# A change to a kernel

A Trainium2 kernel in raw Bass. Each change is traced through the code before it is run; then its result is given, and at the end why.

## The inputs

From the reference program:

~~~python
kernel_name = 'mk_decoder_preln_d1_seqx_r4_f80cf7'
~~~

The reference program's inputs, by name, type and shape:

~~~text
x: float32 [4, 512, 256]
ctx_1024: float32 [4, 512, 256]
L0_attn_w_qkv: float32 [256, 3072]
L0_attn_w_out: float32 [1024, 256]
L0_ffn_w_router: float32 [256, 8]
L0_ffn_w1: float32 [8, 256, 512]
L0_ffn_w3: float32 [8, 256, 512]
L0_ffn_w2: float32 [8, 512, 256]
L0_ffn_sw1: float32 [256, 512]
L0_ffn_sw3: float32 [256, 512]
L0_ffn_sw2: float32 [512, 256]
~~~

## The kernel

This version passes the check below. Parts that the changes do not touch are left out, as marked.

~~~python
from contextlib import ExitStack
import concourse.bass as bass
import concourse.mybir as mybir
from concourse.alu_op_type import AluOpType as ALU
F32 = mybir.dt.float32
BF16 = mybir.dt.bfloat16
U32 = mybir.dt.uint32
I32 = mybir.dt.int32
ACT = mybir.ActivationFunctionType
AXX = mybir.AxisListType.X
P = 128
B, S, D = 4, 512, 256
T = B * S
NT = T // P
QT = S // P
DC = D // P
H = 16
DH = 64
HP = H * DH // P
W = 64
KW = W + P
XD = D // H
XS = 6 * XD
HG = 4
NG = H // HG
NE = 8
F = 512
FC = F // P
TOP = 2
MT = (TOP * T + NE * (P - 1)) // P
assert MT % 2 == 1
SLOTS = MT * P
# ... lines 33 to 35 left out
RING = (4, 5, 7)
def decoder_layer(nc, x, ctx, w_qkv, w_out, w_router, w1, w3, w2, sw1, sw3, sw2, out):
    with ExitStack() as es:
        def sb(name, shape, dt=F32):
            return es.enter_context(nc.sbuf_tensor(name, shape, dt))
        def sem(name):
            return es.enter_context(nc.semaphore(name))
        ps = es.enter_context(nc.psum_tensor("ps", [P, 8, 512], F32))
        xs = sb("xs", [P, NT, D])
        xn = sb("xn", [P, NT, D])
        xnT = sb("xnT", [P, DC, T])
# ... lines 47 to 50 left out
        ident = sb("ident", [P, P])
        ident_b = sb("ident_b", [P, P], BF16)
        mask = sb("mask", [P, 2, KW], BF16)
        WREG = NE * DC * F
        region_a = sb("region_a", [P, 2 * WREG])
        region_b = sb("region_b", [P, 19200])
        def planner(region):
            at = [0]
# ... lines 59 to 71 left out
        wqkv = view(DC, 3, P)
        wo = view(D)
        qa = view(2, S)
        qb = view(2, S)
        kt = view(2, W + S)
        vv = view(2, QT, P)
        pr = region_a[:, 8192:8192 + 4096].rearrange("p (i t h k) -> p i t h k", i=2, t=QT, h=2)
        prT = view(2, QT, KW)
        oT = view(S)
        nmax = sb("nmax", [P, 2, 2 * QT])
# ... lines 82 to 84 left out
        cs = view(NT, D)
        qp = view(H, S, dt=BF16)
        kp = view(H, S, dt=BF16)
        vp = view(QT, H, 32)
        view_split = planner(region_b)
        view_split(3 * NT * D + 2048)
        part = view_split(2, 3, S, dt=BF16)
        rest = view_split(2, S)
        ex = view(2, HG, S)
        xoT = view(S)
        xnm = sb("xnm", [P, 2, HG, QT])
        xm2 = sb("xm2", [P, 2, 2, HG, QT], BF16)
        xmT = sb("xmT", [2 * HG, S], BF16)
        xr = sb("xr", [P, QT, HG])
        xo = sb("xo", [P, QT, HG, XD])
        view = planner(region_a)
        w1s = view(NE, DC * F)
        w3s = view(NE, DC * F)
        view = planner(region_b)
        w2s = view(NE, FC * D)
        wa = view(DC, F)
        wb = view(DC, F)
        wc = view(FC, D)
# ... lines 108 to 114 stand in the diff
        wr = sb("wr", [P, DC, NE])
        lmax = sb("lmax", [P, NT])
        lg = sb("lg", [P, NT, NE])
        top = sb("top", [P, NT, 8])
        tix = sb("tix", [P, NT, 8], U32)
        tixf = sb("tixf", [P, NT, TOP])
        gsum = sb("gsum", [P, NT])
        gate = sb("gate", [P, NT, TOP])
        iota8 = sb("iota8", [P, NE])
        iota_mt = sb("iota_mt", [1, MT])
        hot = sb("hot", [P, TOP, NT, NE])
        sel = sb("sel", [P, NT, NE])
        before = sb("before", [P, P])
# ... lines 128 to 133 left out
        slot_f = sb("slot_f", [P, TOP, NT])
        slot = sb("slot", [P, TOP, NT], U32)
# ... lines 136 to 138 left out
        zrow = sb("zrow", [P, D])
        xsort = nc.dram_tensor("xsort", (SLOTS, D), F32, kind="Internal").ap()
        ysort = nc.dram_tensor("ysort", (SLOTS, D), F32, kind="Internal").ap()
        scr_q = nc.dram_tensor("scr_q", (H, 3, XD, T), BF16, kind="Internal").ap()
        scr_k = nc.dram_tensor("scr_k", (H, 3, XD, T), BF16, kind="Internal").ap()
        x_loaded = [sem(f"x_loaded{b}") for b in range(B)]
        c_loaded = sem("c_loaded")
        stats_ready, mv_ready, var_ready, std_ready = sem("stats_ready"), sem("mv_ready"), sem("var_ready"), sem("std_ready")
        rstd_ready, xn_ready = sem("rstd_ready"), sem("xn_ready")
        turned, xnT_ready = sem("turned"), sem("xnT_ready")
        zeroed, consts_ready = sem("zeroed"), sem("consts_ready")
        hi_ready, rest1_ready, mid_ready, parts_ready = sem("hi_ready"), sem("rest1_ready"), sem("mid_ready"), sem("parts_ready")
        parts_stored = [sem("parts_stored0"), sem("parts_stored1")]
        wqkv_loaded, wo_loaded = sem("wqkv_loaded"), sem("wo_loaded")
        q_filled, k_filled, v_filled = sem("q_filled"), sem("k_filled"), sem("v_filled")
        q_ready, k_ready, v_ready = sem("q_ready"), sem("k_ready"), sem("v_ready")
        scores_filled, max_ready, exp_done = sem("scores_filled"), sem("max_ready"), sem("exp_done")
        rinv_ready, probs_ready = sem("rinv_ready"), sem("probs_ready")
        prT_filled, prT_ready = sem("prT_filled"), sem("prT_ready")
        oT_filled, oT_ready, y_filled = sem("oT_filled"), sem("oT_ready"), sem("y_filled")
        x1_ready = sem("x1_ready")
        split_loaded = [sem(f"split_loaded{g}") for g in range(NG)]
        vp_ready = sem("vp_ready")
        xs_filled = sem("xs_filled")
        nmax_ready, part1_ready, m2_ready = sem("nmax_ready"), sem("part1_ready"), sem("m2_ready")
        m2T_filled, m2T_ready, m_loaded = sem("m2T_filled"), sem("m2T_ready"), sem("m_loaded")
        st_filled, ex_ready, pv_done = sem("st_filled"), sem("ex_ready"), sem("pv_done")
        xoT_ready, xoN_filled, xr_ready, xo_ready, x2_ready = sem("xoT_ready"), sem("xoN_filled"), sem("xr_ready"), sem("xo_ready"), sem("x2_ready")
        wr_loaded, logits_filled, route = sem("wr_loaded"), sem("logits_filled"), sem("route")
        e_ready, exp_e_ready, counts_filled, sel_ready = sem("e_ready"), sem("exp_e_ready"), sem("counts_filled"), sem("sel_ready")
        owner_ready, slots_ready, xsort_zeroed, xsorted = sem("owner_ready"), sem("slots_ready"), sem("xsort_zeroed"), sem("xsorted")
        w13_loaded, w2_loaded, shared_loaded = sem("w13_loaded"), sem("w2_loaded"), sem("shared_loaded")
        h_filled, silu_ready, h_ready = sem("h_filled"), sem("silu_ready"), sem("h_ready")
        e_filled, e_added, x3_stored = sem("e_filled"), sem("e_added"), sem("x3_stored")
        rows_loaded = [sem("rows_loaded0"), sem("rows_loaded1")]
        rowsT_filled, rowsT_ready, g13_filled, g_ready = sem("rowsT_filled"), sem("rowsT_ready"), sem("g13_filled"), sem("g_ready")
# ... lines 175 to 181 stand in the diff
        wqkv_in = w_qkv.rearrange("(c p) (s h n) -> c p s h n", p=P, s=3, h=HP)
        wo_in = w_out.rearrange("(h p) n -> h p n", p=P)
        w1_in, w3_in = (w.rearrange("e (c p) f -> e p c f", p=P) for w in (w1, w3))
        w2_in = w2.rearrange("e (c p) d -> p e c d", p=P)
        xsort_t, ysort_t = (r.rearrange("(j p) d -> j p d", p=P) for r in (xsort, ysort))
        sw1_in, sw3_in, sw2_in = (w.rearrange("(c p) f -> p c f", p=P) for w in (sw1, sw3, sw2))
        def ln_vector(dve, n, x_waits):
            for t in range(NT):
                for s, v in x_waits(t):
                    dve.wait_ge(s, v)
                nc.vector.bn_stats(stats[:, t, :], xs[:, t, :]).then_inc(stats_ready, 1)
            dve.wait_ge(stats_ready, NT * (n + 1))
            for t in range(NT):
                nc.vector.bn_aggr(mv[:, t, :], stats[:, t, :]).then_inc(mv_ready, 1)
            dve.wait_ge(mv_ready, NT * (n + 1))
            nc.vector.tensor_scalar(rstd[:, :], mv[:, :, 1], EPS, None, ALU.add).then_inc(var_ready, 1)
            dve.wait_ge(std_ready, n + 1)
            nc.vector.reciprocal(rstd[:, :], std[:, :]).then_inc(rstd_ready, 1)
            dve.wait_ge(rstd_ready, n + 1)
            for t in range(NT):
                nc.vector.tensor_scalar(xn[:, t, :], xs[:, t, :], mv[:, t, 0:1], rstd[:, t:t + 1],
                                        ALU.subtract, ALU.mult).then_inc(xn_ready, 1)
        def ln_scalar(act, n):
            act.wait_ge(var_ready, n + 1)
            nc.scalar.activation(std[:, :], rstd[:, :], ACT.Sqrt).then_inc(std_ready, 1)
        def turn(pe, src, b, c, bank, done):
# ... lines 208 to 230 stand in the diff
                step(2 * i + 2, 0, not last, i)
            two(0)
            with eng.Fori(1, MT // 2 - 1) as i:
                two(i)
            two(MT // 2 - 1, last=True)
        block = es.enter_context(nc.Block())
        @block.sync
        def _(sp):
            for b in range(B):
                sp.dma_start(xs[:, QT * b:QT * (b + 1), :], x_in[b]).then_inc(x_loaded[b], 16)
            for c in range(DC):
                sp.dma_start(wqkv[:, c, :, :], wqkv_in[c, :, :, 0, :]).then_inc(wqkv_loaded, 16)
            sp.dma_start(wo[:, :], wo_in[0]).then_inc(wo_loaded, 16)
            sp.dma_start(cs[:, :, :], c_in).then_inc(c_loaded, 16)
            def store_parts(scr, n0):
                for n in range(B * DC):
                    b, c = n // DC, n % DC
                    sp.wait_ge(parts_ready, n0 + n + 1)
                    for i in range(3):
                        sp.dma_start(scr[c * 8:(c + 1) * 8, i, :, b * S:(b + 1) * S], part[:, n % 2, i, :]).then_inc(parts_stored[n % 2], 16)
            sp.wait_ge(zeroed, 1)
# ... lines 252 to 263 stand in the diff
            def load_split(b, g):
                hs = slice(HG * g, HG * (g + 1))
                ts = bass.ds(b * S, S)
                for rows, parts, scr, dst in ((0, (0, 1, 2), scr_q, qp), (3 * XD, (0, 1), scr_q, qp), (5 * XD, (0,), scr_q, qp)):
                    n = XD * len(parts)
                    src = scr.rearrange("h i d t -> (i d) h t")[0:n, hs, ts]
                    sp.dma_start(dst[rows:rows + n, hs, :], src).then_inc(split_loaded[g], 16)
                for seg, i in enumerate((0, 0, 0, 1, 1, 2)):
                    src = scr_k[hs, i, :, ts].rearrange("h d t -> d h t")
                    sp.dma_start(kp[XD * seg:XD * (seg + 1), hs, :], src).then_inc(split_loaded[g], 16)
            def load_max(n, g):
                sp.wait_ge(m2T_ready, n + 1)
                for i in range(2):
                    sp.dma_start(qp[XS + i:XS + i + 1, HG * g:HG * (g + 1), :], xmT[HG * i:HG * (i + 1), :]).then_inc(m_loaded, 16)
            def load_w13(e, which):
                dst, src = ((w1s, w1_in), (w3s, w3_in))[which]
                sp.dma_start(dst[:, bass.ds(e, 1), :].rearrange("p e (c f) -> p (e c) f", c=DC), src[e]).then_inc(w13_loaded, 16)
# ... lines 281 to 283 left out
            with sp.Fori(0, B - 1) as b:
                for g in range(NG):
                    n = b * NG + g
                    load_max(n + 1, (g + 1) % NG)
                    sp.wait_ge(st_filled, 16 * (n + 1))
# ... lines 289 to 295 left out
            sp.dma_start(wr[:, :, :], w_router.rearrange("(c p) e -> p c e", p=P)).then_inc(wr_loaded, 16)
            sp.wait_ge(x2_ready, B * NG)
            for dst, src in ((wa, sw1_in), (wb, sw3_in), (wc, sw2_in)):
                sp.dma_start(dst, src).then_inc(shared_loaded, 16)
            for e in range(NE):
                sp.dma_start(w2s[:, e, :].rearrange("p (c d) -> p c d", c=FC), w2_in[:, e]).then_inc(w2_loaded, 16)
            def load_rows(j, par):
                sp.dma_start(xg[:, par, :], xsort_t[j]).then_inc(rows_loaded[par], 16)
            def store_rows(j, par):
                sp.wait_ge(yrow_ready, j + 1)
                sp.dma_start(ysort_t[j], yrow[:, par, :]).then_inc(y_stored[par], 16)
            sp.wait_ge(xsorted, 16 * TOP * NT)
            load_rows(0, 0)
            load_rows(1, 1)
            sp.wait_ge(rowsT_filled, 1)
            load_rows(2, 0)
            with sp.Fori(0, (MT - 3) // 2) as i:
                for k in range(2):
                    j = 2 * i + k
                    sp.wait_ge(rowsT_filled, j + 2)
                    load_rows(j + 3, (k + 1) % 2)
                    store_rows(j, k)
# ... lines 318 to 324 stand in the diff
        def _(pool):
            nc.gpsimd.memset(zrow[:], 0.0).then_inc(zeroed, 1)
            nc.gpsimd.memset(ident[:], 0.0).then_inc(zeroed, 1)
            nc.gpsimd.memset(mask[:], 0.0).then_inc(zeroed, 1)
            nc.gpsimd.iota(iota8[:], [[1, NE]], base=0, channel_multiplier=0,
                           allow_small_or_imprecise_dtypes=True).then_inc(consts_ready, 1)
            nc.gpsimd.memset(qa[:], 0.0).then_inc(consts_ready, 1)
            nc.gpsimd.memset(qb[:], 0.0).then_inc(consts_ready, 1)
            nc.gpsimd.memset(kt[:], 0.0).then_inc(consts_ready, 1)
            nc.gpsimd.memset(pr[:, :, :, :, 0:W], 0.0).then_inc(consts_ready, 1)
            nc.gpsimd.memset(vp[:], 0.0).then_inc(zeroed, 1)
            pool.wait_ge(zeroed, 4)
            nc.gpsimd.memset(kp[XS:XS + 2, :, :], 1.0).then_inc(consts_ready, 1)
            pool.wait_ge(consts_ready, 6)
            nc.gpsimd.memset(vp[:, :, :, XD:XD + 1], 1.0).then_inc(consts_ready, 1)
            nc.gpsimd.affine_select(out=ident[:], in_=ident[:], compare_op=ALU.not_equal, fill=1.0, base=0,
                                    pattern=[[-1, P]], channel_multiplier=1).then_inc(zeroed, 1)
            for v in range(2):
                nc.gpsimd.affine_select(out=mask[:, v, :], in_=mask[:, v, :], compare_op=ALU.is_ge, fill=MASKED,
                                        base=W, pattern=[[-1, KW]], channel_multiplier=1).then_inc(zeroed, 1)
            pool.wait_ge(zeroed, 7)
            nc.gpsimd.tensor_copy(ident_b[:], ident[:]).then_inc(consts_ready, 1)
            for v in range(2):
                nc.gpsimd.affine_select(out=mask[:, v, :], in_=mask[:, v, :], compare_op=ALU.is_ge, fill=MASKED,
                                        base=-1, pattern=[[1, KW]], channel_multiplier=-1).then_inc(zeroed, 1)
            pool.wait_ge(zeroed, 9)
            nc.gpsimd.memset(mask[:, 0, 0:W], MASKED).then_inc(consts_ready, 1)
# ... lines 352 to 358 left out
            nc.gpsimd.affine_select(out=before[:], in_=before[:], compare_op=ALU.is_gt, fill=0.0, base=0,
                                    pattern=[[1, P]], channel_multiplier=-1).then_inc(consts_ready, 1)
            with pool.Fori(0, HP) as hp:
                for b in range(B):
                    n = hp * B + b
                    pool.wait_ge(rinv_ready, n + 1)
                    for t in range(QT):
                        cur = pr[:, b % 2, t, :, W:]
                        inv = rinv[:, b % 2, 2 * t:2 * t + 2].unsqueeze(2).to_broadcast([P, 2, KW])
                        nc.gpsimd.tensor_tensor(cur, cur, inv, ALU.mult).then_inc(probs_ready, 1)
            pool.wait_ge(c_loaded, 16)
            def values(b):
                src = cs[:, bass.ds(b * QT, QT), :].rearrange("p t (h d) -> p t h d", h=H)
                for t in range(QT):
                    nc.gpsimd.tensor_copy(vp[:, t, :, 0:XD], src[:, t]).then_inc(vp_ready, 1)
            values(0)
            with pool.Fori(1, B) as b:
# ... lines 376 to 380 left out
            for t in range(NT):
                for i in range(TOP):
                    nc.gpsimd.indirect_dma_start(out=xsort, out_offset=bass.IndirectOffsetOnAxis(ap=slot[:, i, t:t + 1], axis=0),
                                                 in_=xn[:, t, :], in_offset=None).then_inc(xsorted, 16)
            pool.wait_ge(y_stored[0], 16 * ((MT + 1) // 2))
            pool.wait_ge(y_stored[1], 16 * (MT // 2))
# ... lines 387 to 396 stand in the diff
            for n in range(B * DC):
                b, c = n // DC, n % DC
                act.wait_ge(turned, n + 1)
                nc.scalar.activation(xnT[:, c, b * S:(b + 1) * S], ps[:, n, :], ACT.Copy).then_inc(xnT_ready, 1)
            def split_scalar(n0, turned0, scale):
                for n in range(B * DC):
                    act.wait_ge(turned, turned0 + n + 1)
                    if n0 + n >= 2:
                        act.wait_ge(parts_stored[n % 2], 48 * ((n0 + n) // 2))
                    nc.scalar.activation(part[:, n % 2, 0, :], ps[:, n, :], ACT.Copy, scale=scale).then_inc(hi_ready, 1)
                    act.wait_ge(rest1_ready, n0 + n + 1)
# ... lines 408 to 415 stand in the diff
                                             bias=nmax[:, b % 2, j:j + 1],
# ... lines 417 to 423 stand in the diff
                act.wait_ge(oT_filled, n + 1)
# ... lines 425 to 442 stand in the diff
                act.wait_ge(m2T_filled, n + 1)
                if not isinstance(n, int) or n >= 1:
                    act.wait_ge(m_loaded, 32 * n)
                nc.scalar.activation(xmT[:, :], ps[0:2 * HG, 7, 0:S // 2].bitcast(BF16), ACT.Copy).then_inc(m2T_ready, 1)
            copy_mT(0)
            def cross_group(n, more):
                for u in range(16):
# ... lines 450 to 454 left out
                    if u == 7 and more:
# ... lines 456 to 458 left out
            with act.Fori(0, B - 1) as b:
# ... lines 460 to 464 left out
            for n in range(B * DC):
                b, c = n // DC, n % DC
                act.wait_ge(turned, 3 * B * DC + n + 1)
                nc.scalar.activation(xnT[:, c, b * S:(b + 1) * S], ps[:, n, :], ACT.Copy).then_inc(xnT_ready, 1)
# ... lines 469 to 479 left out
            def copy_rowsT(j, par):
                act.wait_ge(rowsT_filled, j + 1)
                nc.scalar.activation(xgT[:, par, :, :].rearrange("p c t -> p (c t)"), ps[:, 4, 0:D], ACT.Copy).then_inc(rowsT_ready, 1)
# ... lines 483 to 485 left out
            def copy_y(j, par, i):
# ... lines 487 to 489 left out
                nc.scalar.activation(yrow[:, par, :], ps[:, 6 + par, 0:D], ACT.Copy).then_inc(yrow_ready, 1)
# ... lines 491 to 493 left out
            slot_steps(act, lambda j, par, more, i: (copy_rowsT(j + 1, 1 - par) if more else None, silu_rows(j, par), copy_y(j - 1, 1 - par, i)))
# ... lines 495 to 498 left out
        def _(dve):
            ln_vector(dve, 0, lambda t: [(x_loaded[t // QT], 16)])
            def split_vector(n0, scale):
                for n in range(B * DC):
                    dve.wait_ge(hi_ready, n0 + n + 1)
                    nc.vector.scalar_tensor_tensor(rest[:, n % 2, :], ps[:, n, :], scale, part[:, n % 2, 0, :],
                                                   ALU.mult, ALU.subtract).then_inc(rest1_ready, 1)
                    dve.wait_ge(mid_ready, n0 + n + 1)
# ... lines 507 to 559 stand in the diff
                    h, q2 = u // 2, u % 2
                    dve.wait_ge(xs_filled, 8 * n + u + 1)
                    nc.vector.tensor_reduce(xnm[:, par, h, 2 * q2:2 * q2 + 2], ps[:, 2 * (u % 2):2 * (u % 2) + 2, :], AXX,
                                            ALU.max, negate=True).then_inc(nmax_ready, 1)
            def cross_split_max(n, par):
                dve.wait_ge(nmax_ready, 8 * n + 8)
# ... lines 566 to 569 left out
            def cross_add(n, b, g):
# ... lines 571 to 574 left out
                nc.vector.tensor_tensor(xo[:, :, :, :], sums[:, :, :, 0:XD],
                                        xr[:, :, :].unsqueeze(3).to_broadcast([P, QT, HG, XD]), ALU.mult).then_inc(xo_ready, 1)
                dve.wait_ge(xo_ready, n + 1)
                part_x = xs[:, bass.ds(b * QT, QT), g * HG * XD:(g + 1) * HG * XD]
                nc.vector.tensor_tensor(part_x, part_x, xo[:, :, :, :].rearrange("p t h d -> p t (h d)"),
                                        ALU.add).then_inc(x2_ready, 1)
# ... lines 581 to 583 left out
            def cross_group(n, b, g, more):
                if more:
# ... lines 586 to 606 left out
            for t in range(NT):
                last = nc.vector.max(top[:, t, :], lg[:, t, :])
            then(last)
            for t in range(NT):
                last = nc.vector.max_index(tix[:, t, :], top[:, t, :], lg[:, t, :])
            then(last)
            then(nc.vector.tensor_copy(tixf[:, :, :], tix[:, :, 0:TOP]))
            for i in range(TOP):
                last = nc.vector.tensor_tensor(hot[:, i, :, :], iota8[:, :].unsqueeze(1).to_broadcast([P, NT, NE]),
# ... lines 616 to 641 left out
            then(nc.vector.tensor_tensor(slot_e[:, :, :], slot_e[:, :, :], tiles_f[:, :].unsqueeze(1).to_broadcast([P, NT, NE]), ALU.add))
            for i in range(TOP):
                last = nc.vector.tensor_tensor(hot[:, i, :, :], hot[:, i, :, :], slot_e[:, :, :], ALU.mult)
            then(last)
            then(nc.vector.tensor_reduce(slot_f[:, :, :], hot[:, :, :, :], AXX, ALU.add))
            nc.vector.tensor_copy(slot[:, :, :], slot_f[:, :, :]).then_inc(slots_ready, 1)
            then(nc.vector.tensor_tensor(owner_e[:, :, :], iota_mt[:, :].unsqueeze(2).to_broadcast([1, MT, NE - 1]),
                                         ends[0:1, 1, 4:3 + NE].unsqueeze(1).to_broadcast([1, MT, NE - 1]), ALU.is_ge))
            then(nc.vector.tensor_reduce(owner_f[:, :], owner_e[:, :, :], AXX, ALU.add))
            nc.vector.tensor_copy(owner[:, :], owner_f[:, :]).then_inc(owner_ready, 1)
            def add_shared(b):
                for i in range(2):
                    dve.wait_ge(e_filled, 2 * b + i + 1)
                    two = xs[:, QT * b + 2 * i:QT * b + 2 * i + 2, :].rearrange("p t d -> p (t d)")
                    nc.vector.tensor_tensor(two, two, ps[:, 4 + 2 * (b % 2) + i, :], ALU.add).then_inc(e_added, 1)
# ... lines 657 to 660 left out
            def hid_rows(j, par):
                dve.wait_ge(g_ready, j + 1)
                nc.vector.tensor_tensor(hid[:, par, :], gs[:, par, :], ps[:, 2 * par + 1, :], ALU.mult).then_inc(hid_ready, 1)
            def copy_hidT(j, par):
                dve.wait_ge(hidT_filled, j + 1)
                nc.vector.tensor_copy(hidT[:, par, :, :].rearrange("p m t -> p (m t)"), ps[:, 5, :]).then_inc(hidT_ready, 1)
            hid_rows(0, 0)
            slot_steps(dve, lambda j, par, more, i: (copy_hidT(j - 1, 1 - par), hid_rows(j, par)))
            copy_hidT(MT - 1, (MT - 1) % 2)
            for b in range(SHARED_FIRST, B):
# ... lines 671 to 683 stand in the diff
            for n in range(B * DC):
                b, c = n // DC, n % DC
                pe.wait_ge(xn_ready, QT * (b + 1))
                turn(pe, xn, b, c, n, turned)
            pe.wait_ge(c_loaded, 16)
# ... lines 689 to 720 stand in the diff
                        q = (qa, qb)[h][:, b % 2, t * P:(t + 1) * P]
# ... lines 722 to 771 stand in the diff
                turn(pe, xn, b, c, n, turned)
            def cross_scores(n, g, u):
                h, q2 = u // 2, u % 2
                hh = HG * g + h
                if u >= 2 or not isinstance(n, int) or n > 0:
                    pe.wait_ge(nmax_ready, 8 * n + u - 1)
                for j in range(2):
                    mm = nc.tensor.matmul(ps[:, 2 * (u % 2) + j, :], qp[0:XS, hh, (2 * q2 + j) * P:(2 * q2 + j + 1) * P],
                                          kp[0:XS, hh, :], start=True, stop=True)
                mm.then_inc(xs_filled, 1)
            def turn_max(n, par, left=0):
                pe.wait_ge(m2_ready, n + 1)
                if left:
                    pe.wait_ge(x2_ready, left)
                for t in range(QT):
                    o = ps[0:2 * HG, 7, t * P // 2:(t + 1) * P // 2].bitcast(BF16)
                    src = xm2[:, par, :, :, t].rearrange("p i h -> p (i h)")
                    mm = nc.tensor.transpose(o, src, ident_b[:])
                mm.then_inc(m2T_filled, 1)
            def cross_exp_scores(n, g, u):
# ... lines 792 to 794 left out
                mm = nc.tensor.matmul(ps[:, 4 + u % 2, :], kp[0:XS + 2, HG * g + h, k * P:(k + 1) * P], qp[0:XS + 2, HG * g + h, :],
                                      start=True, stop=True)
                mm.then_inc(st_filled, 1)
            def cross_values(n, g, k):
                pe.wait_ge(ex_ready, 16 * n + 4 * k + 4)
                for h in range(HG):
                    mm = nc.tensor.matmul(ps[32 * h:32 * h + 32, 6, :], vp[:, k, HG * g + h, :], ex[:, k % 2, h, :],
# ... lines 802 to 809 left out
            def cross_group(n, b, g, more, more_max):
# ... lines 811 to 829 left out
                for t in range(QT):
                    mm = nc.tensor.transpose(ps[:, 7, t * P:(t + 1) * P], xoT[:, t * P:(t + 1) * P], ident[:])
# ... lines 832 to 843 left out
            for t in range(NT):
                for c in range(DC):
                    mm = nc.tensor.matmul(ps[:, 7, t * NE:(t + 1) * NE], xnT[:, c, t * P:(t + 1) * P], wr[:, c, :],
                                          start=(c == 0), stop=(c == DC - 1))
            mm.then_inc(logits_filled, 1)
            def shared_hidden(b):
                for m in range(FC):
# ... lines 851 to 853 left out
                    for w, bank in ((wa, 2 * (m % 2)), (wb, 2 * (m % 2) + 1)):
                        for c in range(DC):
                            mm = nc.tensor.matmul(ps[:, bank, :], w[:, c, m * P:(m + 1) * P], xnT[:, c, b * S:(b + 1) * S],
                                                  start=(c == 0), stop=(c == DC - 1))
                    mm.then_inc(h_filled, 1)
            def shared_out(b):
# ... lines 860 to 862 left out
                for i in range(2):
                    for j in range(2):
                        t = 2 * i + j
                        for m in range(FC):
                            mm = nc.tensor.matmul(ps[:, 4 + 2 * (b % 2) + i, j * D:(j + 1) * D], ht[:, b % 2, m, t * P:(t + 1) * P],
# ... lines 868 to 881 left out
            def turn_rows(j, par, loads):
                pe.wait_ge(rows_loaded[par], 16 * loads)
                for c in range(DC):
                    mm = nc.tensor.transpose(ps[:, 4, c * P:(c + 1) * P], xg[:, par, c * P:(c + 1) * P], ident[:])
                mm.then_inc(rowsT_filled, 1)
            def rows_hidden(j, par):
                e = pe.value_load(owner[0:1, bass.ds(j, 1)], min_val=0, max_val=NE - 1)
                pe.wait_ge(rowsT_ready, j + 1)
                for w, bank in ((w1s, 2 * par), (w3s, 2 * par + 1)):
                    we = w[:, bass.ds(e, 1), :].rearrange("p e (c f) -> p (e c) f", c=DC)
                    for c in range(DC):
                        mm = nc.tensor.matmul(ps[:, bank, :], xgT[:, par, c, :], we[:, c, :], start=(c == 0), stop=(c == DC - 1))
                mm.then_inc(g13_filled, 1)
            def turn_hid(j, par):
                pe.wait_ge(hid_ready, j + 1)
                for m in range(FC):
                    mm = nc.tensor.transpose(ps[:, 5, m * P:(m + 1) * P], hid[:, par, m * P:(m + 1) * P], ident[:])
                mm.then_inc(hidT_filled, 1)
            def rows_out(j, par):
# ... lines 901 to 903 left out
                for m in range(FC):
                    mm = nc.tensor.matmul(ps[:, 6 + par, 0:D], hidT[:, par, m, :], we[:, m, :], start=(m == 0), stop=(m == FC - 1))
# ... lines 906 to 948 left out
~~~

## The check

Each version is built for the chip and then run in the instruction-level simulator with its race detector on. The run must end, and the outputs must be finite and agree with the reference within bounds. A version can fail by a data race, a semaphore race, a deadlock, NaN or inf, wrong values, a read of memory that it has not written, or a refusal by the build. The simulator fills memory that was never written with NaN and refuses most reads of bytes that still belong to an earlier tile.

## Change 1, to the kernel above

~~~diff
--- before.py
+++ after.py
@@ -108,7 +108,8 @@
         gt = view(2, S)
         ht = view(2, FC, S)
         xg, xgT = xn[:, 0:2, :], xn[:, 2:4, :].rearrange("p i (c t) -> p i c t", c=DC)
-        yrow, yg = xn[:, 4:6, :], xn[:, 6:10, :]
+        yrow = xn[:, 4:6, :]
+        yg = region_a[:, 0:TOP * NT * D].rearrange("p (n d) -> p n d", d=D)
         gs = gt
         hid = ht[:, 0, 0:2, :]
         hidT = ht[:, 0, 2:4, :].rearrange("p i (m t) -> p i m t", m=FC)
@@ -175,7 +176,7 @@
         hid_ready, hidT_filled, hidT_ready, yrow_filled, yrow_ready = sem("hid_ready"), sem("hidT_filled"), sem("hidT_ready"), sem("yrow_filled"), sem("yrow_ready")
         y_stored = [sem("y_stored0"), sem("y_stored1")]
         y_gathered = [sem(f"y_gathered{i}") for i in range(4)]
-        combined = sem("combined")
+        combined0, combined = sem("combined0"), sem("combined")
         x_in = x.rearrange("b (t p) d -> b p t d", p=P)
         c_in = ctx.rearrange("b (t p) d -> p (b t) d", p=P)
         y_out = out.rearrange("b (t p) d -> b p t d", p=P)
@@ -208,23 +209,17 @@
             for t in range(QT):
                 mm = nc.tensor.transpose(ps[:, bank, t * P:(t + 1) * P], src[:, QT * b + t, c * P:(c + 1) * P], ident[:])
             mm.then_inc(done, 1)
-        order = []
-        for b in range(B):
-            if b >= 1:
-                order += [("pT", b - 1, t) for t in range(QT)] + [("y", b - 1, i) for i in range(2)]
-            order += [(s, (b + 1) % B, 0) for s in "qkv"]
-        order += [("pT", B - 1, t) for t in range(QT)] + [("y", B - 1, i) for i in range(2)]
-        bank_of = {use: RING[n % 3] for n, use in enumerate(order)}
-        def bank_left(use, hp, last):
-            at = order.index(use)
-            if last and order[at - 3][0] in "qkv" and order[at - 3][1] == 0:
-                at -= 3
-            if at < 3:
-                return [(x1_ready, 1 + 2 * B * hp), (v_ready, B * hp + 1)]
-            name, b, i = order[at - 3]
-            n = (hp + 1) * B if name in "qkv" and b == 0 else hp * B + b
-            return {"q": [(q_ready, 2 * n + 2)], "k": [(k_ready, n + 1)], "v": [(v_ready, n + 1)],
-                    "pT": [(prT_ready, 7 * n + 2 * i + 1)], "y": [(x1_ready, 2 * n + i + 2)]}[name]
+        def pair_steps(eng, step, finish):
+            def pair(hp, first=False, last=False):
+                for b in range(B):
+                    step(hp, b, not (first and b == 0), not (last and b == B - 1))
+            pair(0, first=True)
+            with eng.Fori(1, HP - 1) as hp:
+                pair(hp)
+            pair(HP - 1, last=True)
+            finish(HP * B - 1, B - 1)
+        BANK = {("pT", 0): 4, ("pT", 1): 5, ("pT", 2): 7, ("pT", 3): 4, ("q", 0): 5, ("k", 0): 7,
+                ("y", 0): 4, ("v", 0): 5, ("y", 1): 7}
         def slot_steps(eng, step):
             def two(i, last=False):
                 step(2 * i + 1, 1, True, i)
@@ -252,12 +247,14 @@
             sp.dma_start(xsort.rearrange("(j p) d -> p j d", p=P),
                          zrow[:, :].unsqueeze(1).to_broadcast([P, MT, D])).then_inc(xsort_zeroed, 16)
             store_parts(scr_k, 0)
-            with sp.Fori(0, HP - 1) as hp:
-                sp.wait_ge(v_filled, hp * B + B)
+            def next_pair(hp):
+                sp.wait_ge(v_filled, hp * B)
                 for c in range(DC):
-                    sp.dma_start(wqkv[:, c, :, :], wqkv_in[c, :, :, hp + 1, :]).then_inc(wqkv_loaded, 16)
-                sp.wait_ge(y_filled, hp * 2 * B + 2 * B)
-                sp.dma_start(wo[:, :], wo_in[hp + 1]).then_inc(wo_loaded, 16)
+                    sp.dma_start(wqkv[:, c, :, :], wqkv_in[c, :, :, hp, :]).then_inc(wqkv_loaded, 16)
+                sp.wait_ge(y_filled, hp * 2 * B)
+                sp.dma_start(wo[:, :], wo_in[hp]).then_inc(wo_loaded, 16)
+            with sp.Fori(1, HP) as hp:
+                next_pair(hp)
             store_parts(scr_q, B * DC)
             for i in range(2):
                 sp.wait_ge(parts_stored[i], 16 * 3 * B * DC)
@@ -318,7 +315,7 @@
             for j in range(MT - 3, MT):
                 store_rows(j, j % 2)
             for b in range(B):
-                sp.wait_ge(combined, 2 * QT * (b + 1))
+                sp.wait_ge(combined, QT * (b + 1))
                 sp.dma_start(y_out[b], xs[:, QT * b:QT * (b + 1), :]).then_inc(x3_stored, 16)
             sp.wait_ge(x3_stored, 16 * B)
         @block.gpsimd
@@ -387,10 +384,8 @@
             for t in range(NT):
                 for i in range(TOP):
                     n = TOP * t + i
-                    if n >= 4:
-                        pool.wait_ge(combined, n - 3)
-                    nc.gpsimd.indirect_dma_start(out=yg[:, n % 4, :], out_offset=None, in_=ysort,
-                                                 in_offset=bass.IndirectOffsetOnAxis(ap=slot[:, i, t:t + 1], axis=0)).then_inc(y_gathered[n % 4], 16)
+                    nc.gpsimd.indirect_dma_start(out=yg[:, n, :], out_offset=None, in_=ysort,
+                                                 in_offset=bass.IndirectOffsetOnAxis(ap=slot[:, i, t:t + 1], axis=0)).then_inc(y_gathered[t % 4], 16)
         @block.scalar
         def _(act):
             ln_scalar(act, 0)
@@ -408,8 +403,9 @@
                     nc.scalar.activation(part[:, n % 2, 1, :], rest[:, n % 2, :], ACT.Copy).then_inc(mid_ready, 1)
             split_scalar(0, B * DC, 1.0)
             def exp_scores(n, b):
-                act.wait_ge(max_ready, n + 1)
                 for t in range(QT):
+                    if t % 2 == 0:
+                        act.wait_ge(max_ready, 2 * n + t // 2 + 1)
                     for h in range(2):
                         j = 2 * t + h
                         nc.scalar.activation(pr[:, b % 2, t, h, W:], ps[:, t, h * KW:(h + 1) * KW], ACT.Exp,
@@ -417,7 +413,7 @@
                                              accum_out=rsum[:, b % 2, j:j + 1]).then_inc(exp_done, 1)
             def copy_q(n, b):
                 act.wait_ge(q_filled, n + 1)
-                bank = bank_of["q", b, 0]
+                bank = BANK["q", 0]
                 nc.scalar.activation(qa[0:DH, b % 2, :], ps[0:DH, bank, :], ACT.Copy, scale=DH ** -0.5).then_inc(q_ready, 1)
                 nc.scalar.activation(qb[DH:P, b % 2, :], ps[DH:P, bank, :], ACT.Copy, scale=DH ** -0.5).then_inc(q_ready, 1)
             def copy_oT(n):
@@ -425,18 +421,14 @@
                 nc.scalar.activation(oT[:, :], ps[:, 6, :], ACT.Copy).then_inc(oT_ready, 1)
             act.wait_ge(consts_ready, 9)
             copy_q(0, 0)
-            def head_pair(hp, last):
-                n0 = hp * B
-                for b in range(B):
-                    exp_scores(n0 + b, b)
-                    if b >= 1:
-                        copy_oT(n0 + b - 1)
-                    if b < B - 1 or not last:
-                        copy_q(n0 + b + 1, (b + 1) % B)
-                copy_oT(n0 + B - 1)
-            with act.Fori(0, HP - 1) as hp:
-                head_pair(hp, False)
-            head_pair(HP - 1, True)
+            def pair_step(hp, b, prior, more):
+                n = hp * B + b
+                if more:
+                    copy_q(n + 1, (b + 1) % B)
+                if prior:
+                    copy_oT(n - 1)
+                exp_scores(n, b)
+            pair_steps(act, pair_step, lambda n, b: copy_oT(n))
             ln_scalar(act, 1)
             split_scalar(B * DC, 2 * B * DC, XD ** -0.5)
             def copy_mT(n):
@@ -507,53 +499,58 @@
                     nc.vector.tensor_tensor(part[:, n % 2, 2, :], rest[:, n % 2, :], part[:, n % 2, 1, :],
                                             ALU.subtract).then_inc(parts_ready, 1)
             split_vector(0, 1.0)
-            def copy_kv(n, b):
-                for filled, ready, name in ((k_filled, k_ready, "k"), (v_filled, v_ready, "v")):
-                    dve.wait_ge(filled, n + 1)
-                    dst = kt[:, b % 2, W:] if name == "k" else vv[:, b % 2, :, :].rearrange("p t n -> p (t n)")
-                    nc.vector.tensor_copy(dst, ps[:, bank_of[name, b, 0], :]).then_inc(ready, 1)
+            def copy_k(n, b):
+                dve.wait_ge(k_filled, n + 1)
+                nc.vector.tensor_copy(kt[:, b % 2, W:], ps[:, BANK["k", 0], :]).then_inc(k_ready, 1)
+            def copy_v(n, b):
+                dve.wait_ge(v_filled, n + 1)
+                nc.vector.tensor_copy(vv[:, b % 2, :, :].rearrange("p t n -> p (t n)"),
+                                      ps[:, BANK["v", 0], :]).then_inc(v_ready, 1)
             def maxima(n, b):
-                dve.wait_ge(scores_filled, QT * (n + 1))
-                s = ps[:, 0:QT, 0:2 * KW].rearrange("p t (h k) -> p t h k", h=2)
-                nc.vector.tensor_reduce(nmax[:, b % 2, :].rearrange("p (t h) -> p t h", h=2), s, AXX, ALU.max,
-                                        negate=True).then_inc(max_ready, 1)
+                for i in range(2):
+                    dve.wait_ge(scores_filled, QT * n + 2 * i + 2)
+                    s = ps[:, 2 * i:2 * i + 2, 0:2 * KW].rearrange("p t (h k) -> p t h k", h=2)
+                    nc.vector.tensor_reduce(nmax[:, b % 2, 4 * i:4 * i + 4].rearrange("p (t h) -> p t h", h=2), s, AXX, ALU.max,
+                                            negate=True).then_inc(max_ready, 1)
             def inverse_sums(n, b):
                 dve.wait_ge(exp_done, 2 * QT * (n + 1))
                 nc.vector.reciprocal(rinv[:, b % 2, :], rsum[:, b % 2, :]).then_inc(rinv_ready, 1)
-            def copy_prT(n, b):
+            def copy_prT(n, t):
+                src = ps[:, BANK["pT", t], :].rearrange("p (h k q) -> p h k q", h=2, k=2)
+                dve.wait_ge(prT_filled, QT * n + t + 1)
+                if t >= 1:
+                    nc.vector.tensor_copy(prT[:, :, t - 1, P:KW], src[:, :, 0, 0:W]).then_inc(prT_ready, 1)
+                nc.vector.tensor_copy(prT[:, :, t, 0:P], src[:, :, 1, :]).then_inc(prT_ready, 1)
+            def add_y(n, b, i):
+                tiles = xs[:, QT * b + 2 * i:QT * b + 2 * i + 2, :].rearrange("p t d -> p (t d)")
+                dve.wait_ge(y_filled, 2 * n + i + 1)
+                nc.vector.tensor_tensor(tiles, tiles, ps[:, BANK["y", i], :], ALU.add).then_inc(x1_ready, 1)
+            dve.wait_ge(consts_ready, 9)
+            copy_k(0, 0)
+            copy_v(0, 0)
+            def pair_step(hp, b, prior, more):
+                n, pb, nb = hp * B + b, (b - 1) % B, (b + 1) % B
+                if prior:
+                    for t in range(QT - 1):
+                        copy_prT(n - 1, t)
+                    copy_prT(n - 1, QT - 1)
+                maxima(n, b)
+                if more:
+                    copy_k(n + 1, nb)
+                if prior:
+                    add_y(n - 1, pb, 0)
+                if more:
+                    copy_v(n + 1, nb)
+                inverse_sums(n, b)
+                if prior:
+                    add_y(n - 1, pb, 1)
+            def pair_finish(n, b):
                 for t in range(QT):
-                    src = ps[:, bank_of["pT", b, t], :].rearrange("p (h k q) -> p h k q", h=2, k=2)
-                    dve.wait_ge(prT_filled, QT * n + t + 1)
-                    if t >= 1:
-                        nc.vector.tensor_copy(prT[:, :, t - 1, P:KW], src[:, :, 0, 0:W]).then_inc(prT_ready, 1)
-                    nc.vector.tensor_copy(prT[:, :, t, 0:P], src[:, :, 1, :]).then_inc(prT_ready, 1)
-            def add_y(n, b):
+                    copy_prT(n, t)
                 for i in range(2):
-                    tiles = xs[:, QT * b + 2 * i:QT * b + 2 * i + 2, :].rearrange("p t d -> p (t d)")
-                    dve.wait_ge(y_filled, 2 * n + i + 1)
-                    nc.vector.tensor_tensor(tiles, tiles, ps[:, bank_of["y", b, i], :], ALU.add).then_inc(x1_ready, 1)
-            dve.wait_ge(consts_ready, 9)
-            nc.vector.sem_inc(x1_ready, 1)
-            copy_kv(0, 0)
-            def head_pair(hp, last):
-                n0 = hp * B
-                for b in range(B):
-                    maxima(n0 + b, b)
-                    if b >= 1:
-                        copy_prT(n0 + b - 1, b - 1)
-                    if b < 1:
-                        copy_kv(n0 + b + 1, (b + 1) % B)
-                    inverse_sums(n0 + b, b)
-                    if b >= 1:
-                        add_y(n0 + b - 1, b - 1)
-                        if b < B - 1 or not last:
-                            copy_kv(n0 + b + 1, (b + 1) % B)
-                copy_prT(n0 + B - 1, B - 1)
-                add_y(n0 + B - 1, B - 1)
-            with dve.Fori(0, HP - 1) as hp:
-                head_pair(hp, False)
-            head_pair(HP - 1, True)
-            ln_vector(dve, 1, lambda t: [(x1_ready, 1 + 2 * HP * B)] if t == 0 else [])
+                    add_y(n, b, i)
+            pair_steps(dve, pair_step, pair_finish)
+            ln_vector(dve, 1, lambda t: [(x1_ready, 2 * HP * B)] if t == 0 else [])
             split_vector(B * DC, XD ** -0.5)
             def cross_max(n, par):
                 for u in range(8):
@@ -671,13 +668,13 @@
                 hidden(b)
                 add_shared(b)
             for t in range(NT):
-                for i in range(TOP):
-                    n = TOP * t + i
-                    dve.wait_ge(y_gathered[n % 4], 16 * (n // 4 + 1))
-                    if i:
-                        dve.wait_ge(combined, n)
-                    nc.vector.scalar_tensor_tensor(xs[:, t, :], yg[:, n % 4, :], gate[:, t, i:i + 1], xs[:, t, :],
-                                                   ALU.mult, ALU.add).then_inc(combined, 1)
+                dve.wait_ge(y_gathered[t % 4], 16 * TOP * (t // 4 + 1))
+                nc.vector.scalar_tensor_tensor(xs[:, t, :], yg[:, TOP * t, :], gate[:, t, 0:1], xs[:, t, :],
+                                               ALU.mult, ALU.add).then_inc(combined0, 1)
+            for t in range(NT):
+                dve.wait_ge(combined0, t + 1)
+                nc.vector.scalar_tensor_tensor(xs[:, t, :], yg[:, TOP * t + 1, :], gate[:, t, 1:2], xs[:, t, :],
+                                               ALU.mult, ALU.add).then_inc(combined, 1)
         @block.tensor
         def _(pe):
             pe.wait_ge(zeroed, 7)
@@ -689,32 +686,35 @@
             for n in range(B * DC):
                 pe.wait_ge(xnT_ready, n + 1)
                 turn(pe, cs, n // DC, n % DC, n, turned)
-            def await_bank(use, hp, last):
-                for s, v in bank_left(use, hp, last):
-                    pe.wait_ge(s, v)
-                return ps[:, bank_of[use], :]
-            def project(b, hp, last, first=False):
-                if first:
-                    pe.wait_ge(parts_ready, B * DC)
-                pe.wait_ge(wqkv_loaded, 32 * (hp + (b == 0 and not first)) + 32)
-                for s, filled in ((0, q_filled), (1, k_filled), (2, v_filled)):
-                    use = ("qkv"[s], b, 0)
-                    o = ps[:, bank_of[use], :] if first else await_bank(use, hp, last)
-                    if s < 2:
-                        for c in range(DC):
-                            mm = nc.tensor.matmul(o, wqkv[:, c, s, :], xnT[:, c, b * S:(b + 1) * S], start=(c == 0), stop=(c == DC - 1))
-                    else:
-                        for t in range(QT):
-                            for c in range(DC):
-                                k0 = b * S + t * P
-                                mm = nc.tensor.matmul(o[:, t * P:(t + 1) * P], xnT[:, c, k0:k0 + P], wqkv[:, c, 2, :],
-                                                      start=(c == 0), stop=(c == DC - 1))
-                    mm.then_inc(filled, 1)
-            def scores(n, b):
+            left = {}
+            def use_bank(use, n, tells):
+                bank = BANK[use]
+                if bank in left:
+                    s, step, count, m = left[bank]
+                    pe.wait_ge(s, (n + (m - now[0])) * step + count)
+                s, step, count, ahead = tells
+                left[bank] = (s, step, count, now[0] + ahead)
+                return ps[:, bank, :]
+            now = [0]
+            def project_qk(s, b, n):
+                name, filled, ready, each = (("q", q_filled, q_ready, 2), ("k", k_filled, k_ready, 1))[s]
+                o = use_bank((name, 0), n, (ready, each, each, 1))
+                for c in range(DC):
+                    mm = nc.tensor.matmul(o, wqkv[:, c, s, :], xnT[:, c, b * S:(b + 1) * S], start=(c == 0), stop=(c == DC - 1))
+                mm.then_inc(filled, 1)
+            def project_v(b, n):
+                o = use_bank(("v", 0), n, (v_ready, 1, 1, 1))
+                for t in range(QT):
+                    for c in range(DC):
+                        k0 = b * S + t * P
+                        mm = nc.tensor.matmul(o[:, t * P:(t + 1) * P], xnT[:, c, k0:k0 + P], wqkv[:, c, 2, :],
+                                              start=(c == 0), stop=(c == DC - 1))
+                mm.then_inc(v_filled, 1)
+            def scores(n, b, prior):
                 pe.wait_ge(q_ready, 2 * n + 2)
                 pe.wait_ge(k_ready, n + 1)
                 for t in range(QT):
-                    if b >= 1:
+                    if prior:
                         pe.wait_ge(exp_done, 2 * QT * (n - 1) + 2 * t + 2)
                     for h in range(2):
                         o = ps[:, t, h * KW:(h + 1) * KW]
@@ -722,50 +722,69 @@
                         nc.tensor.matmul(o, ident_b[:], mask[:, min(t, 1), :], start=True, stop=False)
                         mm = nc.tensor.matmul(o, q, kt[:, b % 2, t * P:t * P + KW], start=False, stop=True)
                     mm.then_inc(scores_filled, 1)
-            def attend(n, b, hp, last):
-                for t in range(QT):
-                    use = ("pT", b, t)
-                    pe.wait_ge(probs_ready, QT * n + t + 1)
-                    bank = await_bank(use, hp, last)
-                    for h in range(2):
-                        for k in ((1,) if t == 0 else (0, 1)):
-                            o = bank[:, (2 * h + k) * P:(2 * h + k + 1) * P]
-                            mm = nc.tensor.transpose(o, pr[:, b % 2, t, h, k * P:(k + 1) * P], ident[:])
-                    mm.then_inc(prT_filled, 1)
-                pe.wait_ge(prT_ready, 7 * n + 7)
-                pe.wait_ge(v_ready, n + 1)
+            def turn_probs(n, b, t):
+                pe.wait_ge(probs_ready, QT * (n - 1) + t + 1)
+                o = use_bank(("pT", t), n, (prT_ready, 7, 2 * t + 1, -1))
+                for h in range(2):
+                    for k in ((1,) if t == 0 else (0, 1)):
+                        mm = nc.tensor.transpose(o[:, (2 * h + k) * P:(2 * h + k + 1) * P], pr[:, b % 2, t, h, k * P:(k + 1) * P], ident[:])
+                mm.then_inc(prT_filled, 1)
+            def attend(n, b):
+                pe.wait_ge(prT_ready, 7 * n)
+                pe.wait_ge(v_ready, n)
                 for t in range(QT):
                     w = KW if t < QT - 1 else P
                     for h in range(2):
                         mm = nc.tensor.matmul(ps[h * DH:(h + 1) * DH, 6, t * P:t * P + w], vv[:, b % 2, t, h * DH:(h + 1) * DH],
                                               prT[:, h, t, 0:w], start=(t == 0), stop=(t == QT - 1), skip_group_check=True)
                 mm.then_inc(oT_filled, 1)
-            def project_out(n, b, hp, last):
-                pe.wait_ge(oT_ready, n + 1)
-                pe.wait_ge(wo_loaded, 16 * hp + 16)
+            def project_out(n, b, i):
+                pe.wait_ge(oT_ready, n)
+                o = use_bank(("y", i), n, (x1_ready, 2, i + 1, -1))
+                for j in range(2):
+                    t = 2 * i + j
+                    mm = nc.tensor.matmul(o[:, j * D:(j + 1) * D], oT[:, t * P:(t + 1) * P], wo[:, :], start=True, stop=True)
+                mm.then_inc(y_filled, 1)
+            pe.wait_ge(consts_ready, 9)
+            pe.wait_ge(parts_ready, B * DC)
+            pe.wait_ge(wqkv_loaded, 32)
+            now[0] = -1
+            for s in range(2):
+                project_qk(s, 0, -1)
+            project_v(0, -1)
+            def pair_step(hp, b, prior, more):
+                n, pb, nb = hp * B + b, (b - 1) % B, (b + 1) % B
+                now[0] += 1
+                if prior:
+                    for t in range(QT - 1):
+                        turn_probs(n, pb, t)
+                scores(n, b, prior)
+                if prior:
+                    turn_probs(n, pb, QT - 1)
+                if more:
+                    if nb == 0:
+                        pe.wait_ge(wqkv_loaded, 32 * (hp + 1) + 32)
+                    project_qk(0, nb, n)
+                if prior:
+                    attend(n, pb)
+                if more:
+                    project_qk(1, nb, n)
+                if prior:
+                    if pb == 0:
+                        pe.wait_ge(wo_loaded, 16 * hp + 16)
+                    project_out(n, pb, 0)
+                if more:
+                    project_v(nb, n)
+                if prior:
+                    project_out(n, pb, 1)
+            def pair_finish(n, b):
+                now[0] += 1
+                for t in range(QT):
+                    turn_probs(n + 1, b, t)
+                attend(n + 1, b)
                 for i in range(2):
-                    bank = await_bank(("y", b, i), hp, last)
-                    for j in range(2):
-                        t = 2 * i + j
-                        mm = nc.tensor.matmul(bank[:, j * D:(j + 1) * D], oT[:, t * P:(t + 1) * P], wo[:, :],
-                                              start=True, stop=True)
-                    mm.then_inc(y_filled, 1)
-            pe.wait_ge(consts_ready, 9)
-            project(0, 0, False, first=True)
-            def head_pair(hp, last):
-                n0 = hp * B
-                for b in range(B):
-                    scores(n0 + b, b)
-                    if b >= 1:
-                        attend(n0 + b - 1, b - 1, hp, last)
-                        project_out(n0 + b - 1, b - 1, hp, last)
-                    if b < B - 1 or not last:
-                        project((b + 1) % B, hp, last)
-                attend(n0 + B - 1, B - 1, hp, last)
-                project_out(n0 + B - 1, B - 1, hp, last)
-            with pe.Fori(0, HP - 1) as hp:
-                head_pair(hp, False)
-            head_pair(HP - 1, True)
+                    project_out(n + 1, b, i)
+            pair_steps(pe, pair_step, pair_finish)
             for n in range(B * DC):
                 b, c = n // DC, n % DC
                 pe.wait_ge(xn_ready, NT + QT * (b + 1))
~~~

### Trace

1. The diff, in order.
   - `yg`: moves from `xn[:, 6:10]` to `region_a[:, 0:8192]`, 32 rows of 256.
   - `combined0` is a new semaphore.
   - `order`/`bank_left` are replaced by `pair_steps` and a fixed `BANK`: 4 = pT0, pT3, y0; 5 = pT1, q, v; 7 = pT2, k, y1.
   - SP: `next_pair(hp)` for hp 1..7 reloads `wqkv` and `wo`; the output store waits on `combined` at QT per batch.
   - Pool: the gathers drop their `combined` wait and signal `y_gathered[t % 4]`.
   - ACT: `max_ready` counts two per step; the step order becomes q, oT, exp.
   - DVE: maxima in halves, k and v copies split, the `x1_ready` sem_inc removed, two combine passes.
   - PE: `use_bank` bookkeeping and an interleaved step.

2. `yg` bytes. HP=8, NT=16 and TOP·NT·D = 8192. WREG = 8·2·512 = 8192, so `yg` covers exactly `w1s`. Could a gather land while PE still reads `w1s`? Pool first waits `y_stored[0]` at 16·20 and `y_stored[1]` at 16·19 (MT=39). Each store follows `yrow_ready`, which follows that tile's matmuls, and PE completes matmuls in program order. The last `w1s` read is therefore earlier. The PE wait on `w13_loaded` is left out of the listing.

3. Loop bookkeeping of `use_bank`. The wait is `(n + (m - now[0])) * step + count`. The prologue has n=-1, now=-1: q sets bank 5 to (q_ready,2,2,m=0). v then waits (-1+1)·2+2 = 2, which is q(0)'s two copies. At step 0, q(1) on bank 5 waits v_ready 1, and k(1) on bank 7 waits k_ready 1. At step 1, pT2 on bank 7 waits k_ready (1+0)+1 = 2, which is k(1). In a middle step n, pT0 waits x1_ready 2(n-2)+1, pT1 waits v_ready n+1 and pT3 waits prT_ready 7(n-1)+1. The loop body is traced once with now 4..7, and the distances repeat from step to step. In the finish, n=32 and now=12: bank 4 has m=10, giving 30·2+1 = 61, which is y0 of step 30. Counts hold without the removed initial increment, and `ln_vector` waits 2·8·4 = 64.

4. Does the interleave deadlock?
   - PE step n runs pT0..2, scores, pT3, q, attend, k, y0, v, y1.
   - ACT runs q(n+1), oT(n-1), exp(n).
   - DVE runs prT(n-1), max(n), k(n+1), y0, v(n+1), inverse(n), y1.
   - PE scores need exp of n-1, finished in ACT's earlier step.
   - Attend needs prT 7n, which DVE does before the maxima. y1 needs k_ready n+2, which comes after the maxima, and those need only scores already issued.
   - `inverse_sums(n)` needs exp(n), which follows oT(n-1), which follows attend.
   Every arrow points to earlier work, so no cycle appears.

5. Buffers reused by parity. `copy_v(n+1)` overwrites the `vv` half read by attend(n-1); PE issues v(n+1) after that attend, and v_filled is attached to its matmul. `prT` has one copy: `copy_prT(n-1,0)` waits prT_filled, and those transposes follow attend(n-2). `oT` is rewritten after oT_filled n, behind both output projections of n-2. Bank 6 is rewritten after project_out(n-2) waited on oT_ready. `pr`, `rsum`, `nmax`: exp(n) follows scores(n), which follow the n-2 transposes, themselves behind the pool multiply and the reciprocal.

6. Score banks and maxima. Half i waits `scores_filled` 4n+2i+2 and reads banks 2i, 2i+1; exp t=0 waits 2n+1 and t=2 waits 2n+2. DVE reads banks 2 and 3 while ACT reads 0 and 1, so no bank is shared. PE rewrites bank t after both exps of n-1 on t.

7. Weight reloads. `next_pair(hp)` waits v_filled 4·hp, so v(4hp-1) is finished before `wqkv` changes. PE at b=3 waits 32(hp+1)+32: 64 for hp=0 and 256 for hp=6; total loads are 8·32 = 256. `wo` reloads after y_filled 8·hp, reached at b=0 of pair hp, and PE waits 16·hp+16 at b=1, at most 128. Next loads are gated behind the preceding waits, so these counters do not mix.

8. Combine arithmetic. Pass one adds slot 2t and raises `combined0`; pass two waits t+1, adds slot 2t+1 and raises `combined`. SP waits 4(b+1), at most 16. Reads and writes of `xs` agree, and the operands are SBUF tensors across the same partitions.

9. Gather semaphores. Removed: `if n >= 4: pool.wait_ge(combined, n - 3)`. Formerly gather n was issued only after gather n-4 on the same semaphore was consumed, so each semaphore had one gather in flight. Now the pool issues all 32 with no wait between them. On `y_gathered[0]` that is t=0, 4, 8, 12: eight DMAs adding 128 in all. DVE at t=0 waits `16 * TOP * (t // 4 + 1)` = 32, at t=4 waits 64, at t=12 waits 128.

10. Can 32 be met by another tile's increments? The Trainium skill on DMA says each DMA's 16 increments come from engines finishing independently, and that two DMAs in flight sharing a semaphore let the later one's early completions fill the earlier one's count. Twelve engines may have posted three increments each (t=0 twice, t=4 once), reaching 36, while another has posted one. DVE then passes the wait before both gathers of t=0 have landed. Does the shared pool queue close this? The same page says nothing orders DMAs across the 16 engines, and only the full count of outstanding work is meaningful. Does any DVE signal hold t=4 back? The gathers no longer wait on `combined` or `combined0`. Only the final wait of each semaphore, 128 at t=12..15, is safe; the waits for t=0..11 are open.

11. Weighing. The attention rewrite is consistent in banks, counts and buffer reuse, and the `yg` move is ordered by `y_stored`. The remaining fault is certain in structure: the waits at 32, 64 and 96 on each `y_gathered` semaphore can be met by different tiles' increments, since the removed `combined` wait alone separated them. A detector should report the mixed wait itself ahead of any wrong value; the stale `yg` read is its consequence. Some doubt remains over whether the detector treats one queue's gathers as ordered. The forecast is a semaphore race.

Verdict before the run: it fails with a semaphore race (chance of passing: 18 in 100).

### Result

The version failed with a semaphore race.

~~~text
SemaphoreRace: DVE (I-2940) waits for semaphore $193 y_gathered0 >= 32, which can be met by Pool (I-679) (incremented it to 16), Pool (I-682) (incremented it to 32) and also by Pool (I-751) (incremented it to 112), Pool (I-754) (incremented it to 128): on hardware the wait may pass after either.
~~~

## Trying a fix

Step 10 found it: `y_gathered0 >= 32` can count I-751 and I-754 (to 112, 128) instead of I-679 and I-682 (to 16, 32). Each tile needs its own semaphore. Pass one also lost the `combined` wait covering `add_shared(3)`'s writes; a wait on `e_added` replaces it.

~~~diff
--- before.py
+++ after.py
@@ -176,5 +176,5 @@
         hid_ready, hidT_filled, hidT_ready, yrow_filled, yrow_ready = sem("hid_ready"), sem("hidT_filled"), sem("hidT_ready"), sem("yrow_filled"), sem("yrow_ready")
         y_stored = [sem("y_stored0"), sem("y_stored1")]
-        y_gathered = [sem(f"y_gathered{i}") for i in range(4)]
+        y_gathered = [sem(f"y_gathered{i}") for i in range(NT)]
         combined0, combined = sem("combined0"), sem("combined")
         x_in = x.rearrange("b (t p) d -> b p t d", p=P)
@@ -386,5 +386,5 @@
                     n = TOP * t + i
                     nc.gpsimd.indirect_dma_start(out=yg[:, n, :], out_offset=None, in_=ysort,
-                                                 in_offset=bass.IndirectOffsetOnAxis(ap=slot[:, i, t:t + 1], axis=0)).then_inc(y_gathered[t % 4], 16)
+                                                 in_offset=bass.IndirectOffsetOnAxis(ap=slot[:, i, t:t + 1], axis=0)).then_inc(y_gathered[t], 16)
         @block.scalar
         def _(act):
@@ -668,6 +668,7 @@
                 hidden(b)
                 add_shared(b)
+            dve.wait_ge(e_added, 2 * B)
             for t in range(NT):
-                dve.wait_ge(y_gathered[t % 4], 16 * TOP * (t // 4 + 1))
+                dve.wait_ge(y_gathered[t], 16 * TOP)
                 nc.vector.scalar_tensor_tensor(xs[:, t, :], yg[:, TOP * t, :], gate[:, t, 0:1], xs[:, t, :],
                                                ALU.mult, ALU.add).then_inc(combined0, 1)
~~~

Each `y_gathered[t]` now receives two increments of 16, and the wait for 32 needs both, so no other tile can meet it. Twelve more semaphores are taken; with `y_gathered0` at $193 the chip's 256 likely suffice. The `e_added` wait expects two increments for each of four batches, where the early batches' calls likely stand in left-out lines. Too high a count there would deadlock. A fault elsewhere in the rewritten attention could still surface. Chance of passing: 85 in 100.

The patched version passed the check.

The run confirms that the patched version passes the check; it was not run on a chip. The patch cures the fault and keeps all gathers free to overlap, at the price of twelve more semaphores. The hunk with `dve.wait_ge(e_added, 2 * B)` was not run alone, so its need is not proven. The try's likely reading of the left-out `add_shared` calls was a guess, and the wait was met. Waiting for each old semaphore's full 128 would also mend the gather waits.

## Why change 1 failed

The deciding rule is in the Trainium skill's DMA page: when DMAs in flight share a semaphore, later ones' early engine completions can fill an earlier count. It reports stale reads from this in one test program on trn2, so a run on a chip could go wrong too: DVE can read `yg` before the rows land.

The passing kernel issued gather n only after the combine of gather n-4, so one gather was in flight per semaphore.

The trace in hindsight. The forecast was right, for the right cause: steps 9 and 10 decided it. The result settles step 11's doubt for this wait: the increments of one queue's gathers are not taken as ordered.

Step 8 left out that pass one reads `xs` tiles last written by `add_shared` on the same engine. For the tiles of the last `add_shared`, the print shows no wait on a DVE completion in between. In the old loop, `dve.wait_ge(combined, n)` on the first tile's second add stood between those writes and the adds of every later tile. The patched version adds `dve.wait_ge(e_added, 2 * B)`; whether its absence alone fails was not run.

To carry over. When a change drops the wait that kept one DMA in flight per semaphore, check every partial wait on that semaphore: it is safe only if each increment it does not count is ordered after the wait, or after the increments it counts.
